# A change to a kernel

A Trainium2 kernel in Tile for eight cores. Each change is traced through the code before it is run; then its result is given, and at the end why.

## The inputs

From the reference program:

~~~python
kernel_name = 'mk_perceiver_d1_seqx_r4_ec94cd'
~~~

The reference program's inputs, by name, type and shape, before any split over the cores:

~~~text
x: bfloat16 [4, 64, 256]
ctx_1024: bfloat16 [4, 1024, 256]
L0_xattn_Wq: bfloat16 [256, 1024]
L0_xattn_Wk: bfloat16 [256, 1024]
L0_xattn_Wv: bfloat16 [256, 1024]
L0_xattn_Wo: bfloat16 [1024, 256]
L0_xattn_bo: bfloat16 [256]
L0_attn_Wq: bfloat16 [256, 256]
L0_attn_Wk: bfloat16 [256, 256]
L0_attn_Wv: bfloat16 [256, 256]
L0_attn_rel_bias_table: bfloat16 [1023, 16]
L0_attn_ln_gamma: bfloat16 [256]
L0_attn_ln_beta: bfloat16 [256]
L0_ffn_Wq: bfloat16 [16, 256, 16]
L0_ffn_Wk: bfloat16 [16, 256, 16]
L0_ffn_Wv: bfloat16 [16, 256, 16]
L0_ffn_gate_W: bfloat16 [256, 8]
L0_ffn_W1: bfloat16 [8, 256, 1024]
L0_ffn_b1: bfloat16 [8, 1024]
L0_ffn_W2: bfloat16 [8, 1024, 256]
L0_ffn_b2: bfloat16 [8, 256]
L0_ffn_ln1_g: bfloat16 [256]
L0_ffn_ln1_b: bfloat16 [256]
L0_ffn_ln2_g: bfloat16 [256]
L0_ffn_ln2_b: bfloat16 [256]
~~~

## The kernel

This version passes the check below.

~~~python
from concourse import mybir
import concourse.bass as bass
BF = mybir.dt.bfloat16
F = mybir.dt.float32
FR = mybir.dt.float32r
ACT = mybir.ActivationFunctionType
OP = mybir.AluOpType
AX = mybir.AxisListType
ET = mybir.EngineType
GROUPS = [list(range(8))]
def input_shard_spec():
    ab = ("core_a", "core_b")
    return {
        "x": (ab, None, None),
        "ctx_1024": (ab, None, None),
        "L0_xattn_Wq": (None, "hbm"),
        "L0_xattn_Wk": (None, "hbm"),
        "L0_xattn_Wv": (None, "hbm"),
        "L0_xattn_Wo": ("hbm", None),
    }
def kernel(tc, ins, outs):
    nc = tc.nc
    V, S, G, T = nc.vector, nc.scalar, nc.gpsimd, nc.tensor
    S.preload_act_table_set("natural_log_exp_and_others")
    with tc.sbuf_pool(name="w", bufs=1) as wp, tc.sbuf_pool(name="a", bufs=1) as ap_, tc.sbuf_pool(name="r", bufs=2) as rp, \
            tc.manual_schedule(engines={ET.PE, ET.Activation, ET.DVE, ET.SP}):
        def wt(shape, dt, name):
            return wp.tile(shape, dt, name=name)
        def at(shape, dt, name):
            return ap_.tile(shape, dt, name=name)
        def rt(shape, dt, name):
            return rp.tile(shape, dt, name=name)
        ld = nc.sync.dma_start
        x_sb = wt([64, 256], BF, "x_sb")
        ld(x_sb[:], ins["x"][0])
        wk = wt([128, 2, 512], BF, "wk")
        ld(wk[:], ins["L0_xattn_Wk"].rearrange("(k p) f -> p k f", p=128))
        wq = wt([128, 2, 512], BF, "wq")
        ld(wq[:], ins["L0_xattn_Wq"].rearrange("(k p) f -> p k f", p=128))
        cv = ins["ctx_1024"][0].rearrange("(t p) d -> p t d", p=128)
        ctx = []
        for q in range(2):
            c_ = wt([128, 4, 256], BF, f"ctx{q}")
            ld(c_[:], cv[:, 4 * q:4 * q + 4])
            ctx.append(c_)
        wv = wt([128, 2, 512], BF, "wv")
        ld(wv[:], ins["L0_xattn_Wv"].rearrange("(k p) f -> p k f", p=128))
        wo = wt([128, 4, 256], BF, "wo")
        ld(wo[:], ins["L0_xattn_Wo"].rearrange("(k p) f -> p k f", p=128))
        def bcast_row(name, nm, n=64):
            t = wt([n, 256], BF, nm)
            ld(t[:], bass.AP(tensor=ins[name], offset=0, ap=[[0, n], [1, 256]]))
            return t
        bo = bcast_row("L0_xattn_bo", "bo")
        waT = []
        for nm in ("q", "k", "v"):
            t = wt([128, 2, 256], BF, "wa" + nm)
            ld(t[:], ins["L0_attn_W" + nm].rearrange("(k p) f -> p k f", p=128))
            waT.append(t)
        brow = wt([64, 64, 16], BF, "brow")
        ld(brow[:].rearrange("p i h -> p (i h)"), bass.AP(tensor=ins["L0_attn_rel_bias_table"], offset=0, ap=[[16, 64], [1, 1024]]))
        ag, ab = bcast_row("L0_attn_ln_gamma", "ag"), bcast_row("L0_attn_ln_beta", "ab")
        wf = []
        for nm in ("q", "k", "v"):
            t = wt([128, 2, 16, 16], BF, "wf" + nm)
            for k in range(2):
                ld(t[:, k], ins["L0_ffn_W" + nm][:, k * 128:(k + 1) * 128, :].rearrange("h p f -> p h f"))
            wf.append(t)
        onesb = wt([128, 512], BF, "onesb")
        V.memset(onesb[:], 1.0)
        ones = wt([128, 128], F, "ones")
        V.memset(ones[:], 1.0)
        eps = wt([128, 1], F, "eps")
        V.memset(eps[:], 1e-5)
        zf = wt([128, 288], F, "zf")
        V.memset(zf[:], 0.0)
        idb = wt([128, 128], BF, "idb")
        G.affine_select(out=idb[:], in_=onesb[:, 0:128], pattern=[[-1, 128]], compare_op=OP.is_equal, fill=0.0, base=0, channel_multiplier=1)
        pv = nc.vector.partition_id()
        par = pv % 2
        pb = (pv // 2) * 2
        ps_ = nc.scalar.partition_id()
        spar = ps_ % 2
        def stats(src):
            n = src.shape[0]
            bn = rt([64, 6], F, "bn")
            V.bn_stats(bn[0:n], src)
            mv = rt([64, 2], F, "mv")
            V.bn_aggr(mv[0:n], bn[0:n])
            lv = rt([64, 1], F, "lv")
            S.activation(lv[0:n], mv[0:n, 1:2], ACT.Ln, bias=eps[0:n], scale=1.0)
            rs = rt([64, 1], F, "rs")
            S.activation(rs[0:n], lv[0:n], ACT.Exp, scale=-0.5)
            return mv[0:n, 0:1], rs[0:n]
        part = at([64, 256], F, "part")
        xb = at([64, 256], F, "xb")
        with tc.psum_pool(name="psS", bufs=2) as pS, tc.psum_pool(name="psT", bufs=2) as pT, tc.psum_pool(name="psM", bufs=1) as pM:
            scr = pS.tile([128, 1024], F, name="s")
            def warm(n, w=512):
                for i in range(n):
                    T.matmul(scr[:, 0:w], onesb[:, 0:128], onesb[:, 0:w], start=True, stop=True)
            warm(6)
            wkp = pT.tile([128, 4, 256], BF, name="t")
            for c in range(4):
                for k in range(2):
                    T.transpose(wkp[:, c, k * 128:(k + 1) * 128], wk[:, k, c * 128:(c + 1) * 128], idb[:])
            mu, rs = stats(x_sb[:])
            xn = at([64, 256], BF, "xn")
            V.tensor_scalar(xn[:], x_sb[:], mu, rs, op0=OP.subtract, op1=OP.mult)
            xnp = pT.tile([128, 2, 64], BF, name="t")
            for k in range(2):
                T.transpose(xnp[:, k], xn[:, k * 128:(k + 1) * 128], idb[0:64, 0:64])
            wkT = [at([128, 2, 256], BF, f"wkT{h}") for h in range(2)]
            S.copy(wkT[0][:], wkp[:, 0:2])
            xnT = at([128, 2, 64], BF, "xnT")
            V.tensor_copy(xnT[:], xnp[:])
            V.tensor_copy(wkT[1][:], wkp[:, 2:4])
            qp = pM.tile([128, 4, 64], F, name="m0")
            for c in range(4):
                for k in range(2):
                    T.matmul(qp[:, c], wq[:, k, c * 128:(c + 1) * 128], xnT[:, k], start=(k == 0), stop=(k == 1))
            qT = at([128, 4, 64], BF, "qT")
            S.activation(qT[:], qp[:], ACT.Copy, scale=0.125)
            warm(2)
            QT = [at([128, 2, 128], BF, f"QT{t}") for t in range(4)]
            Qp = [pS.tile([128, 4, 2, 2, 64], F, name="s")]
            def qk(t):
                pr, h = t // 2, t % 2
                for c in range(2):
                    for k in range(2):
                        T.matmul(Qp[0][:, t, k, c], wkT[h][64 * pr:64 * pr + 64, c, k * 128:(k + 1) * 128], qT[64 * pr:64 * pr + 64, 2 * h + c], start=True, stop=True)
            def qev(t, eng):
                eng(QT[t][:], Qp[0][:, t].rearrange("p k c i -> p k (c i)"))
            ctxT = [[at([128, 512], BF, f"ctxT{q}{k}") for k in range(2)] for q in range(2)]
            ctp = {}
            def ctx_tr(q):
                ps = pT.tile([128, 2, 4, 128], BF, name="t")
                for k in range(2):
                    for t in range(4):
                        T.transpose(ps[:, k, t], ctx[q][:, t, k * 128:(k + 1) * 128], idb[:])
                ctp[q] = ps
            def ctx_ev(q, k, eng):
                eng(ctxT[q][k][:], ctp[q][:, k].rearrange("p a b -> p (a b)"))
            sps, P, sm, Pn, PTp, PT = {}, {}, {}, {}, {}, {}
            def sim(t, q):
                if q == 0:
                    sps[t] = pS.tile([128, 1024], F, name="s")
                for k in range(2):
                    T.matmul(sps[t][:, q * 512:(q + 1) * 512], QT[t][:, k], ctxT[q][k][:], start=(k == 0), stop=(k == 1))
            def mxe(t):
                nm = rt([128, 1], F, "nm")
                V.tensor_reduce(nm[:], sps[t][:], axis=AX.X, op=OP.max, negate=True)
                P[t] = rt([128, 1024], BF, "P")
                sm[t] = rt([128, 1], F, "sm")
                S.activation(P[t][:], sps[t][:], ACT.Exp, bias=nm[:], scale=1.0, accum_out=sm[t][:])
            def norm(t):
                ri = rt([128, 1], F, "ri")
                V.reciprocal(ri[:], sm[t][:])
                Pn[t] = rt([128, 1024], BF, "Pn")
                V.tensor_scalar(Pn[t][:], P[t][:], ri[:], None, op0=OP.mult)
            def tr(t):
                PTp[t] = pT.tile([128, 8, 128], BF, name="t")
                for j in range(8):
                    T.transpose(PTp[t][:, j], Pn[t][:, j * 128:(j + 1) * 128], idb[:])
                PT[t] = [rt([128, 4, 128], BF, f"PT{q}") for q in range(2)]
            def pev(t, q):
                (S.copy if q else V.tensor_copy)(PT[t][q][:], PTp[t][:, 4 * q:4 * q + 4])
            ZT = [at([128, 2, 128], BF, f"ZT{t}") for t in range(4)]
            zps = {}
            def zmm(t):
                zps[t] = pM.tile([128, 2, 128], F, name=f"m{t % 2}")
                for j in range(8):
                    for k in range(2):
                        T.matmul(zps[t][:, k], ctx[j // 4][:, j % 4, k * 128:(k + 1) * 128], PT[t][j // 4][:, j % 4], start=(j == 0 and k == 0), stop=(j == 7), skip_group_check=True)
            oT = [at([128, 2, 64], BF, f"oT{h}") for h in range(2)]
            ops = {}
            def out(pr, h):
                t = 2 * pr + h
                for c in range(2):
                    hd = 2 * (2 * h + c) + pr
                    for k in range(2):
                        T.matmul(ops[0][64 * pr:64 * pr + 64, h, c], wv[:, k, hd * 64:(hd + 1) * 64], ZT[t][:, k, c * 64:c * 64 + 64], start=(k == 0), stop=(k == 1))
            qk(0)
            qk(1)
            ctx_tr(0)
            qk(2)
            qk(3)
            qev(0, V.tensor_copy)
            qev(1, S.copy)
            ctx_ev(0, 0, V.tensor_copy)
            ctx_ev(0, 1, S.copy)
            ctx_tr(1)
            warm(2)
            sim(0, 0)
            qev(2, V.tensor_copy)
            ctx_ev(1, 0, V.tensor_copy)
            ctx_ev(1, 1, S.copy)
            qev(3, S.copy)
            sim(0, 1)
            sim(1, 0)
            sim(1, 1)
            mxe(0)
            mxe(1)
            norm(0)
            tr(0)
            pev(0, 0)
            pev(0, 1)
            sim(2, 0)
            sim(2, 1)
            norm(1)
            tr(1)
            zmm(0)
            mxe(2)
            pev(1, 0)
            pev(1, 1)
            S.copy(ZT[0][:], zps[0][:])
            sim(3, 0)
            sim(3, 1)
            zmm(1)
            mxe(3)
            norm(2)
            tr(2)
            pev(2, 0)
            pev(2, 1)
            S.copy(ZT[1][:], zps[1][:])
            zmm(2)
            norm(3)
            tr(3)
            pev(3, 0)
            pev(3, 1)
            S.copy(ZT[2][:], zps[2][:])
            ops[0] = pS.tile([128, 2, 2, 64], F, name="s")
            out(0, 0)
            out(0, 1)
            out(1, 0)
            V.tensor_copy(oT[0][:], ops[0][:, 0])
            S.copy(oT[1][0:64], ops[0][0:64, 1])
            zmm(3)
            V.tensor_copy(ZT[3][:, 0], zps[3][:, 0])
            S.copy(ZT[3][:, 1], zps[3][:, 1])
            yp = pM.tile([64, 256], F, name="m0")
            for c in range(2):
                T.matmul(yp[:], oT[0][:, c], wo[:, c], start=(c == 0), stop=False)
            out(1, 1)
            V.tensor_copy(oT[1][64:128], ops[0][64:128, 1])
            for c in range(2):
                T.matmul(yp[:], oT[1][:, c], wo[:, 2 + c], start=False, stop=(c == 1))
            G.tensor_tensor(xb[:], x_sb[:], bo[:], op=OP.add)
            G.tensor_scalar(xb[:], xb[:], 0.5, None, op0=OP.mult)
            V.tensor_tensor(part[:], yp[:], xb[:], op=OP.add)
        every = at([64, 8, 256], F, "every")
        with tc.collective(replica_groups=GROUPS, shared_outs=[every[:]], sems=1) as cc:
            (recv,) = cc.sems
            inc = cc.remote_dma_broadcast_einops(every[:], part[:], remote_sem=recv, repeat="R p f -> S p R f")
            cc.wait_inc(recv, inc, acquire=[every[:]])
        W1 = [wt([128, 2, 1024], BF, f"W1_{e}") for e in range(8)]
        W2 = [wt([128, 8, 256], BF, f"W2_{e}") for e in range(8)]
        def ldW1(e):
            ld(W1[e][:], ins["L0_ffn_W1"][e].rearrange("(k p) f -> p k f", p=128))
        def ldW2(e):
            ld(W2[e][:], ins["L0_ffn_W2"][e].rearrange("(k p) f -> p k f", p=128))
        gate = wt([128, 2, 8], BF, "gate")
        ld(gate[:], ins["L0_ffn_gate_W"].rearrange("(k p) e -> p k e", p=128))
        g1, b1r = bcast_row("L0_ffn_ln1_g", "g1", 32), bcast_row("L0_ffn_ln1_b", "b1r", 32)
        g2, b2r = bcast_row("L0_ffn_ln2_g", "g2", 32), bcast_row("L0_ffn_ln2_b", "b2r", 32)
        eb1 = wt([16, 4, 128], BF, "eb1")
        ld(eb1[:], ins["L0_ffn_b1"].rearrange("(a b) (t p) -> (b t) a p", b=2, p=128))
        eb2 = wt([8, 256], BF, "eb2")
        ld(eb2[:], ins["L0_ffn_b2"][:, :])
        for e in range(2):
            ldW1(e)
        gdum = wt([1, 4], F, "gdum")
        ld(gdum[:], part[0:1, 0:4])
        for e in range(2, 8):
            ldW1(e)
        for e in range(8):
            ldW2(e)
        def asel(out, in_, pattern, base, cm, op=OP.is_equal, fill=0.0):
            G.affine_select(out=out, in_=in_, pattern=pattern, compare_op=op, fill=fill, base=base, channel_multiplier=cm)
        idf = wt([128, 128], F, "idf")
        asel(idf[:], ones[:], [[-1, 128]], 0, 1)
        idr = wt([128, 128], FR, "idr")
        G.tensor_copy(idr[:], idf[:])
        m4 = wt([128, 4], F, "m4")
        G.memset(m4[:], 0.0)
        for b in range(2):
            asel(m4[64 * b:64 * b + 64], ones[64 * b:64 * b + 64, 0:4], [[-16, 4]], 0, 1, op=OP.is_ge)
            asel(m4[64 * b:64 * b + 64], m4[64 * b:64 * b + 64], [[16, 4]], 15, -1, op=OP.is_ge)
        qzB, qzC, vblks = [], [], []
        for e in range(2):
            t = wt([128, 2, 64], FR, f"qzB{e}")
            G.tensor_copy(t[:].rearrange("p a b -> p (a b)"), zf[:, 0:128])
            qzB.append(t)
            t = wt([128, 4, 32], FR, f"qzC{e}")
            G.tensor_copy(t[:].rearrange("p a b -> p (a b)"), zf[:, 0:128])
            qzC.append(t)
        for st_ in range(2):
            vb = wt([128, 8, 2, 18], FR, f"vblk{st_}")
            G.tensor_copy(vb[:].rearrange("p a b c -> p (a b c)"), zf[:])
            for b in range(2):
                G.tensor_copy(vb[64 * b:64 * b + 64, :, b, 16:18], ones[64 * b:64 * b + 64, 0:16].rearrange("p (a b) -> p a b", a=8))
            vblks.append(vb)
        Bfr = wt([128, 8, 64], FR, "Bfr")
        arev = wt([64, 2, 64], BF, "arev")
        asel(arev[:], onesb[0:64, 0:128].rearrange("p (a b) -> p a b", a=2), [[0, 2], [1, 64]], -63, 1)
        WF = [t[:].rearrange("p k h f -> p k (h f)") for t in wf]
        negm2 = wt([128, 96], BF, "negm2")
        G.memset(negm2[:], 0.0)
        for b in range(4):
            asel(negm2[32 * b:32 * b + 32], negm2[32 * b:32 * b + 32], [[-1, 96]], 32, 1, op=OP.is_ge, fill=-1e30)
        sel16 = wt([16, 16, 32], BF, "sel16")
        asel(sel16[:], onesb[0:16].rearrange("p (a b) -> p a b", a=16), [[-1, 16], [0, 32]], 0, 1)
        sel2 = wt([8, 8, 32], BF, "sel2")
        asel(sel2[:], onesb[0:8, 0:256].rearrange("p (a b) -> p a b", a=8), [[-1, 8], [0, 32]], 0, 1)
        istk = wt([128, 32], FR, "istk")
        bm = wt([128, 4], F, "bm")
        for b in range(4):
            asel(istk[32 * b:32 * b + 32], ones[32 * b:32 * b + 32, 0:32], [[-1, 32]], 0, 1)
        asel(bm[:], ones[:, 0:4], [[-32, 4]], 0, 1, op=OP.is_ge)
        asel(bm[:], bm[:], [[32, 4]], 31, -1, op=OP.is_ge)
        with tc.psum_pool(name="psB", bufs=7) as pB, tc.psum_pool(name="psW", bufs=1) as pW:
            def pt(shape, dt=F):
                return pB.tile(shape, dt, name="b")
            scr = pW.tile([128, 512], F, name="scr")
            def warm(n, w=512):
                for i in range(n):
                    T.matmul(scr[:, 0:w], onesb[:, 0:128], onesb[:, 0:w], start=True, stop=True)
            WA = []
            for i, t in enumerate(waT):
                ps = pt([128, 2, 256], BF)
                for k in range(2):
                    for e in range(2):
                        T.transpose(ps[:, k, e * 128:(e + 1) * 128], t[:, e, k * 128:(k + 1) * 128], idb[:])
                w = wt([128, 2, 256], BF, f"WA{i}")
                S.copy(w[:], ps[:])
                WA.append(w[:])
            for q in range(2):
                ps = pt([128, 32, 16])
                T.matmul(ps[:].rearrange("p i h -> p (i h)"), arev[:].rearrange("p a b -> p (a b)"), brow[:, 32 * q:32 * q + 32].rearrange("p i h -> p (i h)"), start=True, stop=True)
                for b in range(2):
                    (S.copy if q else V.tensor_copy)(Bfr[64 * b:64 * b + 64, :, 32 * q:32 * q + 32], ps[64 * b:64 * b + 64].rearrange("p i (a b) -> p a b i", b=2)[:, :, b])
            warm(6)
            negm = wt([128, 64], BF, "negm")
            selp = wt([64, 32], FR, "selp")
            V.tensor_copy(negm[:], negm2[:, bass.ds(32 - 32 * par, 64)])
            V.tensor_copy(selp[:], idf[0:64, bass.ds(32 * par, 32)])
            x1 = at([64, 256], F, "x1")
            V.tensor_tensor(x1[:], every[:, bass.ds(pb, 1)].rearrange("p a f -> p (a f)"), every[:, bass.ds(pb + 1, 1)].rearrange("p a f -> p (a f)"), op=OP.add)
            def project(src, W, qz, own):
                ps = pt([128, 2, 64], FR)
                for k in range(2):
                    T.transpose(ps[:, k], src[:, k * 128:(k + 1) * 128], idr[0:64, 0:64])
                xh = rt([128, 2, 64], BF, "xh")
                V.tensor_copy(xh[:], ps[:])
                xl = rt([128, 2, 64], BF, "xl")
                V.tensor_tensor(xl[:], ps[:], xh[:], op=OP.subtract)
                kxs, kq = [], []
                for e in range(2):
                    kq.append(pt([128, 2, 64]))
                for w in (1, 0):
                    for e in range(2):
                        for x_ in (xh, xl):
                            for k in range(2):
                                T.matmul(kq[e][:, w], W[w][:, k, e * 128:(e + 1) * 128], x_[:, k], start=(k == 0 and x_ is xh), stop=(k == 1 and x_ is xl))
                for e in range(2):
                    kx = rt([128, 4, 64], FR, f"kx{e}")
                    V.tensor_tensor(kx[:], kq[e][:, 1].unsqueeze(1).broadcast_to([128, 4, 64]), m4[:].unsqueeze(2).broadcast_to([128, 4, 64]), op=OP.mult)
                    kxs.append(kx)
                    for s in range(2):
                        if own:
                            S.copy(qz[e][64 * s:64 * s + 64, 2 * e + s], kq[e][64 * s:64 * s + 64, 0, bass.ds(32 * spar, 32)])
                        else:
                            S.copy(qz[e][64 * s:64 * s + 64, s], kq[e][64 * s:64 * s + 64, 0])
                return kxs, (xh, xl)
            def values(xT, W, vblk):
                vp = pt([128, 256])
                for x_ in xT:
                    for k in range(2):
                        for b in range(2):
                            T.matmul(vp[64 * b:64 * b + 64], x_[:, k], W[2][:, k], start=(k == 0 and x_ is xT[0]), stop=(k == 1 and x_ is xT[1]))
                vv = vp[:].rearrange("p (a b f) -> p a b f", a=8, b=2)
                for b in range(2):
                    S.copy(vblk[64 * b:64 * b + 64, :, b, 0:16], vv[64 * b:64 * b + 64, :, b, :])
            def softmax_un(sp, n):
                m = rt([128, n], F, "mx")
                V.tensor_reduce(m[:], sp[:], axis=AX.X, op=OP.max)
                sc = rt([128, n, 64], F, "sc")
                V.tensor_tensor(sc[:], sp[:], m[:].unsqueeze(2).broadcast_to([128, n, 64]), op=OP.subtract)
                pe = rt([128, n * 64], FR, "pe")
                S.activation(pe[:], sc[:].rearrange("p a b -> p (a b)"), ACT.Exp, scale=0.0625)
                return pe
            def ln_apply(os_, n, gam, res, out):
                mu, rs = stats(os_)
                tmp = rt([64, 256], F, "lt")
                V.scalar_tensor_tensor(tmp[0:n], os_, mu, gam, op0=OP.subtract, op1=OP.mult)
                V.scalar_tensor_tensor(out, tmp[0:n], rs, res, op0=OP.mult, op1=OP.add)
            mu, rs = stats(x1[:])
            xn1 = at([64, 256], FR, "xn1")
            V.tensor_scalar(xn1[:], x1[:], mu, rs, op0=OP.subtract, op1=OP.mult)
            x1b = at([64, 256], F, "x1b")
            G.tensor_tensor(x1b[:], x1[:], ab[:], op=OP.add)
            kxs, xT = project(xn1, WA, qzB, False)
            sp = []
            for e in range(2):
                p = pt([128, 4, 64])
                T.matmul(p[:].rearrange("p a b -> p (a b)"), qzB[e][:].rearrange("p a b -> p (a b)"), kxs[e][:].rearrange("p a b -> p (a b)"), start=True, stop=True)
                sp.append(p)
            values(xT, WA, vblks[0])
            vblk = vblks[0]
            ob = pt([64, 8, 2, 18])
            for a in range(8):
                T.matmul(ob[:, a].rearrange("p b f -> p (b f)"), Bfr[:, a], vblk[:, a].rearrange("p b f -> p (b f)"), start=True, stop=True)
            pes = [softmax_un(sp[e], 4) for e in range(2)]
            obs = at([64, 16, 16], F, "obs")
            o = pt([64, 8, 2, 18])
            for e in range(2):
                tp = pt([128, 2, 128], FR)
                for c in range(2):
                    T.transpose(tp[:, c], pes[e][:, c * 128:(c + 1) * 128], idr[:])
                pT_ = rt([128, 2, 128], FR, "pT")
                (S.copy if e == 0 else V.tensor_copy)(pT_[:], tp[:])
                if e == 0:
                    S.copy(obs[:], ob[:].rearrange("p a b f -> p (a b) f")[:, :, 0:16])
                for s in range(2):
                    for c in range(2):
                        a = 4 * e + 2 * s + c
                        T.matmul(o[:, a].rearrange("p b f -> p (b f)"), pT_[:, c, s * 64:(s + 1) * 64], vblk[:, a].rearrange("p b f -> p (b f)"), start=True, stop=True)
            o16 = o[:].rearrange("p a b f -> p (a b) f")
            ri = at([64, 16], F, "riB")
            V.reciprocal(ri[:], o16[:, :, 16])
            os_ = at([64, 256], F, "osB")
            os3 = os_[:].rearrange("p (a b) -> p a b", a=16)
            V.tensor_tensor(os3, o16[:, :, 0:16], ri[:].unsqueeze(2).broadcast_to([64, 16, 16]), op=OP.mult)
            V.tensor_tensor(os3, os3, obs[:], op=OP.add)
            x2 = at([64, 256], F, "x2")
            ln_apply(os_[:], 64, ag[:], x1b[:], x2[:])
            mu, rs = stats(x2[:])
            xr = [at([64, 256], FR, f"xr{i}") for i in range(2)]
            n2 = xr[1]
            V.tensor_scalar(n2[:], x2[:], mu, rs, op0=OP.subtract, op1=OP.mult)
            G.tensor_copy(xr[0][:], x2[:])
        with tc.psum_pool(name="psC", bufs=4) as pB, tc.psum_pool(name="psH", bufs=1) as pH:
            def pt(shape, dt=F):
                return pB.tile(shape, dt, name="b")
            hps = [pH.tile([128, 2, 8, 32], F, name=f"h{i}") for i in range(4)]
            for i in range(4):
                T.matmul(hps[i][:].rearrange("p a b c -> p (a b c)"), eb1[:, i], sel16[:].rearrange("p a b -> p (a b)"), start=True, stop=False, skip_group_check=True)
            kxs, xT = project(n2, WF, qzC, True)
            sp = pt([128, 4, 64])
            spf = sp[:].rearrange("p a b -> p (a b)")
            T.matmul(sp[:], idb[:], negm[:].unsqueeze(1).broadcast_to([128, 4, 64]), start=True, stop=False)
            for e in range(2):
                T.matmul(spf, qzC[e][:].rearrange("p a b -> p (a b)"), kxs[e][:].rearrange("p a b -> p (a b)"), start=False, stop=(e == 1))
            vblk = vblks[1]
            values(xT, WF, vblk)
            pe = softmax_un(sp, 4)
            own = pt([32, 2, 256])
            for i in range(2):
                T.matmul(own[:, i], selp[:], xr[i][:], start=True, stop=True)
            owns = at([32, 2, 256], F, "owns")
            S.copy(owns[:], own[:])
            n2b = at([32, 256], F, "n2b")
            G.tensor_tensor(n2b[:], owns[:, 1], b1r[:], op=OP.add)
            xb2 = at([32, 256], F, "xb2")
            G.tensor_tensor(xb2[:], owns[:, 0], b2r[:], op=OP.add)
            o = pt([32, 8, 2, 18])
            tp = pt([128, 2, 128], FR)
            for c in range(2):
                T.transpose(tp[:, c], pe[:, c * 128:(c + 1) * 128], idr[:])
            pTs = [rt([128, 128], FR, f"pTc{c}") for c in range(2)]
            V.tensor_copy(pTs[0][:], tp[:, 0])
            S.copy(pTs[1][:], tp[:, 1])
            for c in range(2):
                for es in range(4):
                    a = 2 * es + c
                    T.matmul(o[:, a].rearrange("p b f -> p (b f)"), pTs[c][:, es * 32:(es + 1) * 32], vblk[:, a].rearrange("p b f -> p (b f)"), start=True, stop=True)
            o16 = o[:].rearrange("p a b f -> p (a b) f")
            ri = at([32, 16], F, "riC")
            V.reciprocal(ri[:], o16[:, :, 16])
            os_ = at([32, 256], F, "osC")
            V.tensor_tensor(os_[:].rearrange("p (a b) -> p a b", a=16), o16[:, :, 0:16], ri[:].unsqueeze(2).broadcast_to([32, 16, 16]), op=OP.mult)
            y = at([32, 256], F, "y")
            ln_apply(os_[:], 32, g1[:], n2b[:], y[:])
            xy = at([32, 256], F, "xy")
            G.tensor_tensor(xy[:], xb2[:], y[:], op=OP.add)
            yps = pt([128, 2, 32])
            for k in range(2):
                T.transpose(yps[:, k], y[:, k * 128:(k + 1) * 128], idf[0:32, 0:32])
            yT = at([128, 2, 4, 32], BF, "yT")
            V.tensor_copy(yT[:], yps[:].unsqueeze(2).broadcast_to([128, 2, 4, 32]))
            yTl = at([128, 2, 4, 32], BF, "yTl")
            V.tensor_tensor(yTl[:], yps[:].unsqueeze(2).broadcast_to([128, 2, 4, 32]), yT[:], op=OP.subtract)
            o2 = [pt([128, 256]) for g in range(2)]
            def gemm1(e):
                for t in range(8):
                    for k in range(2):
                        T.matmul(hps[e // 2][:, e % 2, t], W1[e][:, k, t * 128:(t + 1) * 128], yT[:, k, 0], start=False, stop=(k == 1 and t == 7 and e % 2 == 1), skip_group_check=True)
            hs = [at([128, 2, 8, 32], BF, f"hs{i}") for i in range(4)]
            def relu(i):
                if i % 2 == 0:
                    S.activation(hs[i][:], hps[i][:], ACT.Relu)
                else:
                    V.tensor_scalar(hs[i][:], hps[i][:], 0.0, None, op0=OP.max)
            def gemm2(g):
                for t in range(8):
                    for c in range(4):
                        e = 4 * g + c
                        T.matmul(o2[g][32 * c:32 * c + 32], hs[e // 2][:, e % 2, t], W2[e][:, t], start=False, stop=(t == 7), skip_group_check=True)
            for g in range(2):
                T.matmul(o2[g][:], sel2[:, 4 * g:4 * g + 4].rearrange("p a b -> p (a b)"), eb2[:], start=True, stop=False, skip_group_check=True)
            gemm1(0)
            lg = pt([128, 8])
            for y_ in (yT, yTl):
                for k in range(2):
                    T.matmul(lg[:], y_[:, k].rearrange("p a b -> p (a b)"), gate[:, k], start=(k == 0 and y_ is yT), stop=(k == 1 and y_ is yTl))
            gemm1(1)
            gemm1(2)
            gemm1(3)
            m8 = at([128, 8], F, "m8")
            ls = at([128, 8], F, "ls")
            V.tensor_copy(ls[:], lg[:])
            V.max(m8[:], ls[:])
            nm1 = at([128, 1], F, "nm1")
            V.tensor_scalar(nm1[:], m8[:, 0:1], -1.0, None, op0=OP.mult)
            ex = at([128, 8], F, "ex")
            S.activation(ex[:], ls[:], ACT.Exp, bias=nm1[:], scale=1.0)
            relu(0)
            gemm1(4)
            gemm1(5)
            wx = at([128, 2, 4], F, "wx")
            den = at([128, 1], F, "den")
            V.scalar_tensor_tensor(wx[:].rearrange("p a b -> p (a b)"), ls[:], m8[:, 1:2], ex[:], op0=OP.is_ge, op1=OP.mult, accum_out=den[:])
            relu(1)
            gemm2(0)
            gemm1(6)
            gemm1(7)
            rd = at([128, 1], F, "rd")
            V.reciprocal(rd[:], den[:])
            wm = at([128, 2, 4], F, "wm")
            V.tensor_tensor(wm[:], wx[:], bm[:].unsqueeze(1).broadcast_to([128, 2, 4]), op=OP.mult)
            wr = at([128, 2], F, "wr")
            V.tensor_reduce(wr[:], wm[:], axis=AX.X, op=OP.add)
            w2 = at([128, 2], F, "w2")
            V.tensor_scalar(w2[:], wr[:], rd[:], None, op0=OP.mult)
            relu(2)
            S.activation(hs[3][:, 0], hps[3][:, 0], ACT.Relu)
            V.tensor_scalar(hs[3][:, 1], hps[3][:, 1], 0.0, None, op0=OP.max)
            os2 = [at([128, 256], FR, f"os2{g}") for g in range(2)]
            S.activation(os2[0][:], o2[0][:], ACT.Identity, scale=w2[:, 0:1])
            gemm2(1)
            V.tensor_scalar(os2[1][:], o2[1][:], w2[:, 1:2], None, op0=OP.mult)
            fp = pt([32, 256])
            for g in range(2):
                T.matmul(fp[:], istk[:], os2[g][:], start=(g == 0), stop=(g == 1))
            fo = at([32, 256], BF, "fo")
            ln_apply(fp[:], 32, g2[:], xy[:], fo[:])
            ev3 = at([32, 8, 256], BF, "ev3")
            with tc.collective(replica_groups=GROUPS, shared_outs=[ev3[:]], sems=1) as cc:
                (recv,) = cc.sems
                inc = cc.remote_dma_broadcast_einops(ev3[:], fo[:], remote_sem=recv, repeat="R p f -> S p R f")
                cc.wait_inc(recv, inc, acquire=[ev3[:]])
            ld(outs[0].rearrange("b (u t) d -> t b u d", u=2), ev3[:].rearrange("p (b u) f -> p b u f", u=2))
~~~

## The check

Each version is built for the chip and then run in the instruction-level simulator with its race detector on. The run must end, and the outputs must be finite and agree with the reference within bounds. A version can fail by a data race, a semaphore race, a deadlock, NaN or inf, wrong values, a read of memory that it has not written, or a refusal by the build. The simulator fills memory that was never written with NaN and refuses most reads of bytes that still belong to an earlier tile. Tile gives a tile its slot at its first write; tiles of one tag take their slots in the order in which the code first writes them, while other ready work may be reordered; a deadlock over slots is found when the kernel is built. The race detector takes semaphore waits and drains, with what follows from them, as order. Queue order serves between TensorE's matmuls and transposes, except in the row-tile case below; on another engine it does not order a compute instruction's write after an earlier compute instruction's read, whatever the distance. It also counts as data races, when nothing orders them, two engines on one PSUM bank and 32-partition quadrant, reads included; two matmuls from different row tiles of one tiling mode into one bank and quadrant; and two Pool instructions in which different Q7 cores both read or both write the same 16 partitions, the cores being counted from each operand's start partition. A wait on an engine's compute instruction covers its earlier compute instructions. Most reads of SBUF or PSUM bytes last written under another tensor's name are refused, padding included.

## Change 1, to the kernel above

~~~diff
--- before.py
+++ after.py
@@ -81,10 +81,11 @@
         pb = (pv // 2) * 2
         ps_ = nc.scalar.partition_id()
         spar = ps_ % 2
-        def stats(src):
+        def stats(src, bn=None):
             n = src.shape[0]
-            bn = rt([64, 6], F, "bn")
-            V.bn_stats(bn[0:n], src)
+            if bn is None:
+                bn = rt([64, 6], F, "bn")
+                V.bn_stats(bn[0:n], src)
             mv = rt([64, 2], F, "mv")
             V.bn_aggr(mv[0:n], bn[0:n])
             lv = rt([64, 1], F, "lv")
@@ -94,53 +95,73 @@
             return mv[0:n, 0:1], rs[0:n]
         part = at([64, 256], F, "part")
         xb = at([64, 256], F, "xb")
-        with tc.psum_pool(name="psS", bufs=2) as pS, tc.psum_pool(name="psT", bufs=2) as pT, tc.psum_pool(name="psM", bufs=1) as pM:
-            scr = pS.tile([128, 1024], F, name="s")
+        QT = [at([128, 2, 128], BF, f"QT{t}") for t in range(4)]
+        ctxT = [[at([128, 512], BF, f"ctxT{q}{k}") for k in range(2)] for q in range(2)]
+        with tc.psum_pool(name="psU", bufs=8) as pU:
+            def ut(shape, dt=F):
+                return pU.tile(shape, dt, name="u")
+            scr = ut([128, 512])
             def warm(n, w=512):
                 for i in range(n):
                     T.matmul(scr[:, 0:w], onesb[:, 0:128], onesb[:, 0:w], start=True, stop=True)
             warm(6)
-            wkp = pT.tile([128, 4, 256], BF, name="t")
-            for c in range(4):
-                for k in range(2):
-                    T.transpose(wkp[:, c, k * 128:(k + 1) * 128], wk[:, k, c * 128:(c + 1) * 128], idb[:])
+            wkp = [ut([128, 2, 256], BF) for h in range(2)]
+            def wk_tr(h):
+                for c in range(2):
+                    for k in range(2):
+                        T.transpose(wkp[h][:, c, k * 128:(k + 1) * 128], wk[:, k, (2 * h + c) * 128:(2 * h + c + 1) * 128], idb[:])
+            wk_tr(0)
             mu, rs = stats(x_sb[:])
             xn = at([64, 256], BF, "xn")
             V.tensor_scalar(xn[:], x_sb[:], mu, rs, op0=OP.subtract, op1=OP.mult)
-            xnp = pT.tile([128, 2, 64], BF, name="t")
+            xnp = ut([128, 2, 64], BF)
             for k in range(2):
                 T.transpose(xnp[:, k], xn[:, k * 128:(k + 1) * 128], idb[0:64, 0:64])
+            wk_tr(1)
             wkT = [at([128, 2, 256], BF, f"wkT{h}") for h in range(2)]
-            S.copy(wkT[0][:], wkp[:, 0:2])
+            S.copy(wkT[0][:], wkp[0][:])
             xnT = at([128, 2, 64], BF, "xnT")
             V.tensor_copy(xnT[:], xnp[:])
-            V.tensor_copy(wkT[1][:], wkp[:, 2:4])
-            qp = pM.tile([128, 4, 64], F, name="m0")
+            V.tensor_copy(wkT[1][:], wkp[1][:])
+            qp = ut([128, 4, 64])
             for c in range(4):
                 for k in range(2):
                     T.matmul(qp[:, c], wq[:, k, c * 128:(c + 1) * 128], xnT[:, k], start=(k == 0), stop=(k == 1))
             qT = at([128, 4, 64], BF, "qT")
             S.activation(qT[:], qp[:], ACT.Copy, scale=0.125)
-            warm(2)
-            QT = [at([128, 2, 128], BF, f"QT{t}") for t in range(4)]
-            Qp = [pS.tile([128, 4, 2, 2, 64], F, name="s")]
+            warm(1)
+            Qp = [ut([128, 2, 2, 2, 64]) for pr in range(2)]
+            ctp = {}
             def qk(t):
                 pr, h = t // 2, t % 2
                 for c in range(2):
                     for k in range(2):
-                        T.matmul(Qp[0][:, t, k, c], wkT[h][64 * pr:64 * pr + 64, c, k * 128:(k + 1) * 128], qT[64 * pr:64 * pr + 64, 2 * h + c], start=True, stop=True)
+                        T.matmul(Qp[pr][:, h, k, c], wkT[h][64 * pr:64 * pr + 64, c, k * 128:(k + 1) * 128], qT[64 * pr:64 * pr + 64, 2 * h + c], start=True, stop=True)
             def qev(t, eng):
-                eng(QT[t][:], Qp[0][:, t].rearrange("p k c i -> p k (c i)"))
-            ctxT = [[at([128, 512], BF, f"ctxT{q}{k}") for k in range(2)] for q in range(2)]
-            ctp = {}
-            def ctx_tr(q):
-                ps = pT.tile([128, 2, 4, 128], BF, name="t")
-                for k in range(2):
-                    for t in range(4):
-                        T.transpose(ps[:, k, t], ctx[q][:, t, k * 128:(k + 1) * 128], idb[:])
-                ctp[q] = ps
+                eng(QT[t][:], Qp[t // 2][:, t % 2].rearrange("p k c i -> p k (c i)"))
+            def ctx_tr(q, k):
+                ctp[q, k] = ut([128, 4, 128], BF)
+                for t in range(4):
+                    T.transpose(ctp[q, k][:, t], ctx[q][:, t, k * 128:(k + 1) * 128], idb[:])
             def ctx_ev(q, k, eng):
-                eng(ctxT[q][k][:], ctp[q][:, k].rearrange("p a b -> p (a b)"))
+                eng(ctxT[q][k][:], ctp[q, k][:].rearrange("p a b -> p (a b)"))
+            qk(0)
+            qk(1)
+            ctx_tr(0, 0)
+            ctx_tr(0, 1)
+            qk(2)
+            qk(3)
+            ctx_tr(1, 0)
+            ctx_tr(1, 1)
+            qev(0, V.tensor_copy)
+            ctx_ev(0, 0, V.tensor_copy)
+            ctx_ev(0, 1, S.copy)
+            ctx_ev(1, 0, V.tensor_copy)
+            qev(1, S.copy)
+            ctx_ev(1, 1, S.copy)
+            qev(2, V.tensor_copy)
+            qev(3, V.tensor_copy)
+        with tc.psum_pool(name="psT", bufs=2) as pT, tc.psum_pool(name="psM", bufs=1) as pM, tc.psum_pool(name="psS", bufs=2) as pS:
             sps, P, sm, Pn, PTp, PT = {}, {}, {}, {}, {}, {}
             def sim(t, q):
                 if q == 0:
@@ -159,13 +180,13 @@
                 Pn[t] = rt([128, 1024], BF, "Pn")
                 V.tensor_scalar(Pn[t][:], P[t][:], ri[:], None, op0=OP.mult)
             def tr(t):
-                PTp[t] = pT.tile([128, 8, 128], BF, name="t")
+                PTp[t] = [pT.tile([128, 4, 128], BF, name="t") for q in range(2)]
                 for j in range(8):
-                    T.transpose(PTp[t][:, j], Pn[t][:, j * 128:(j + 1) * 128], idb[:])
+                    T.transpose(PTp[t][j // 4][:, j % 4], Pn[t][:, j * 128:(j + 1) * 128], idb[:])
                 PT[t] = [rt([128, 4, 128], BF, f"PT{q}") for q in range(2)]
             def pev(t, q):
-                (S.copy if q else V.tensor_copy)(PT[t][q][:], PTp[t][:, 4 * q:4 * q + 4])
-            ZT = [at([128, 2, 128], BF, f"ZT{t}") for t in range(4)]
+                (S.copy if q else V.tensor_copy)(PT[t][q][:], PTp[t][q][:])
+            ZT = [at([128, 2, 128], BF, f"ZT{t}") for t in range(3)]
             zps = {}
             def zmm(t):
                 zps[t] = pM.tile([128, 2, 128], F, name=f"m{t % 2}")
@@ -174,28 +195,12 @@
                         T.matmul(zps[t][:, k], ctx[j // 4][:, j % 4, k * 128:(k + 1) * 128], PT[t][j // 4][:, j % 4], start=(j == 0 and k == 0), stop=(j == 7), skip_group_check=True)
             oT = [at([128, 2, 64], BF, f"oT{h}") for h in range(2)]
             ops = {}
-            def out(pr, h):
-                t = 2 * pr + h
+            def out(pr, h, z):
                 for c in range(2):
                     hd = 2 * (2 * h + c) + pr
                     for k in range(2):
-                        T.matmul(ops[0][64 * pr:64 * pr + 64, h, c], wv[:, k, hd * 64:(hd + 1) * 64], ZT[t][:, k, c * 64:c * 64 + 64], start=(k == 0), stop=(k == 1))
-            qk(0)
-            qk(1)
-            ctx_tr(0)
-            qk(2)
-            qk(3)
-            qev(0, V.tensor_copy)
-            qev(1, S.copy)
-            ctx_ev(0, 0, V.tensor_copy)
-            ctx_ev(0, 1, S.copy)
-            ctx_tr(1)
-            warm(2)
+                        T.matmul(ops[0][64 * pr:64 * pr + 64, h, c], wv[:, k, hd * 64:(hd + 1) * 64], z(k)[:, c * 64:c * 64 + 64], start=(k == 0), stop=(k == 1))
             sim(0, 0)
-            qev(2, V.tensor_copy)
-            ctx_ev(1, 0, V.tensor_copy)
-            ctx_ev(1, 1, S.copy)
-            qev(3, S.copy)
             sim(0, 1)
             sim(1, 0)
             sim(1, 1)
@@ -203,45 +208,50 @@
             mxe(1)
             norm(0)
             tr(0)
-            pev(0, 0)
-            pev(0, 1)
             sim(2, 0)
             sim(2, 1)
             norm(1)
+            pev(0, 0)
+            pev(0, 1)
             tr(1)
-            zmm(0)
+            sim(3, 0)
+            sim(3, 1)
             mxe(2)
             pev(1, 0)
             pev(1, 1)
+            zmm(0)
+            mxe(3)
             S.copy(ZT[0][:], zps[0][:])
-            sim(3, 0)
-            sim(3, 1)
+            norm(2)
             zmm(1)
-            mxe(3)
-            norm(2)
             tr(2)
+            norm(3)
             pev(2, 0)
             pev(2, 1)
+            tr(3)
             S.copy(ZT[1][:], zps[1][:])
             zmm(2)
-            norm(3)
-            tr(3)
             pev(3, 0)
             pev(3, 1)
-            S.copy(ZT[2][:], zps[2][:])
             ops[0] = pS.tile([128, 2, 2, 64], F, name="s")
-            out(0, 0)
-            out(0, 1)
-            out(1, 0)
-            V.tensor_copy(oT[0][:], ops[0][:, 0])
+            z3 = [pM.tile([128, 128], F, name="m1"), pS.tile([128, 128], F, name="s")]
+            ZT3 = [at([128, 128], BF, f"ZT3{k}") for k in range(2)]
+            for k in range(2):
+                for j in range(8):
+                    T.matmul(z3[k][:], ctx[j // 4][:, j % 4, k * 128:(k + 1) * 128], PT[3][j // 4][:, j % 4], start=(j == 0), stop=(j == 7))
+                if k == 0:
+                    S.copy(ZT[2][:], zps[2][:])
+                    out(0, 0, lambda k: ZT[0][:, k])
+                    out(0, 1, lambda k: ZT[1][:, k])
+                    out(1, 0, lambda k: ZT[2][:, k])
+                    S.copy(ZT3[0][:], z3[0][:])
+            V.tensor_copy(ZT3[1][:], z3[1][:])
+            S.copy(oT[0][:], ops[0][:, 0])
             S.copy(oT[1][0:64], ops[0][0:64, 1])
-            zmm(3)
-            V.tensor_copy(ZT[3][:, 0], zps[3][:, 0])
-            S.copy(ZT[3][:, 1], zps[3][:, 1])
+            out(1, 1, lambda k: ZT3[k][:])
             yp = pM.tile([64, 256], F, name="m0")
             for c in range(2):
                 T.matmul(yp[:], oT[0][:, c], wo[:, c], start=(c == 0), stop=False)
-            out(1, 1)
             V.tensor_copy(oT[1][64:128], ops[0][64:128, 1])
             for c in range(2):
                 T.matmul(yp[:], oT[1][:, c], wo[:, 2 + c], start=False, stop=(c == 1))
@@ -340,13 +350,9 @@
                 for b in range(2):
                     (S.copy if q else V.tensor_copy)(Bfr[64 * b:64 * b + 64, :, 32 * q:32 * q + 32], ps[64 * b:64 * b + 64].rearrange("p i (a b) -> p a b i", b=2)[:, :, b])
             warm(6)
-            negm = wt([128, 64], BF, "negm")
-            selp = wt([64, 32], FR, "selp")
-            V.tensor_copy(negm[:], negm2[:, bass.ds(32 - 32 * par, 64)])
-            V.tensor_copy(selp[:], idf[0:64, bass.ds(32 * par, 32)])
             x1 = at([64, 256], F, "x1")
             V.tensor_tensor(x1[:], every[:, bass.ds(pb, 1)].rearrange("p a f -> p (a f)"), every[:, bass.ds(pb + 1, 1)].rearrange("p a f -> p (a f)"), op=OP.add)
-            def project(src, W, qz, own):
+            def project(src, W, qz, own, vblk):
                 ps = pt([128, 2, 64], FR)
                 for k in range(2):
                     T.transpose(ps[:, k], src[:, k * 128:(k + 1) * 128], idr[0:64, 0:64])
@@ -354,33 +360,31 @@
                 V.tensor_copy(xh[:], ps[:])
                 xl = rt([128, 2, 64], BF, "xl")
                 V.tensor_tensor(xl[:], ps[:], xh[:], op=OP.subtract)
-                kxs, kq = [], []
-                for e in range(2):
-                    kq.append(pt([128, 2, 64]))
-                for w in (1, 0):
+                kq = [[pt([128, 64]) for w in range(2)] for e in range(2)]
+                for x_ in (xh, xl):
                     for e in range(2):
-                        for x_ in (xh, xl):
+                        for w in (1, 0):
                             for k in range(2):
-                                T.matmul(kq[e][:, w], W[w][:, k, e * 128:(e + 1) * 128], x_[:, k], start=(k == 0 and x_ is xh), stop=(k == 1 and x_ is xl))
+                                T.matmul(kq[e][w][:], W[w][:, k, e * 128:(e + 1) * 128], x_[:, k], start=(k == 0 and x_ is xh), stop=(k == 1 and x_ is xl))
+                kxs = []
                 for e in range(2):
                     kx = rt([128, 4, 64], FR, f"kx{e}")
-                    V.tensor_tensor(kx[:], kq[e][:, 1].unsqueeze(1).broadcast_to([128, 4, 64]), m4[:].unsqueeze(2).broadcast_to([128, 4, 64]), op=OP.mult)
+                    V.tensor_tensor(kx[:], kq[e][1][:].unsqueeze(1).broadcast_to([128, 4, 64]), m4[:].unsqueeze(2).broadcast_to([128, 4, 64]), op=OP.mult)
                     kxs.append(kx)
                     for s in range(2):
                         if own:
-                            S.copy(qz[e][64 * s:64 * s + 64, 2 * e + s], kq[e][64 * s:64 * s + 64, 0, bass.ds(32 * spar, 32)])
+                            S.copy(qz[e][64 * s:64 * s + 64, 2 * e + s], kq[e][0][64 * s:64 * s + 64, bass.ds(32 * spar, 32)])
                         else:
-                            S.copy(qz[e][64 * s:64 * s + 64, s], kq[e][64 * s:64 * s + 64, 0])
-                return kxs, (xh, xl)
-            def values(xT, W, vblk):
+                            S.copy(qz[e][64 * s:64 * s + 64, s], kq[e][0][64 * s:64 * s + 64])
                 vp = pt([128, 256])
-                for x_ in xT:
+                for x_ in (xh, xl):
                     for k in range(2):
                         for b in range(2):
-                            T.matmul(vp[64 * b:64 * b + 64], x_[:, k], W[2][:, k], start=(k == 0 and x_ is xT[0]), stop=(k == 1 and x_ is xT[1]))
+                            T.matmul(vp[64 * b:64 * b + 64], x_[:, k], W[2][:, k], start=(k == 0 and x_ is xh), stop=(k == 1 and x_ is xl))
                 vv = vp[:].rearrange("p (a b f) -> p a b f", a=8, b=2)
                 for b in range(2):
                     S.copy(vblk[64 * b:64 * b + 64, :, b, 0:16], vv[64 * b:64 * b + 64, :, b, :])
+                return kxs
             def softmax_un(sp, n):
                 m = rt([128, n], F, "mx")
                 V.tensor_reduce(m[:], sp[:], axis=AX.X, op=OP.max)
@@ -389,51 +393,59 @@
                 pe = rt([128, n * 64], FR, "pe")
                 S.activation(pe[:], sc[:].rearrange("p a b -> p (a b)"), ACT.Exp, scale=0.0625)
                 return pe
-            def ln_apply(os_, n, gam, res, out):
-                mu, rs = stats(os_)
+            def ln_apply(os_, n, gam, res, out, bn=None):
+                mu, rs = stats(os_, bn)
                 tmp = rt([64, 256], F, "lt")
                 V.scalar_tensor_tensor(tmp[0:n], os_, mu, gam, op0=OP.subtract, op1=OP.mult)
                 V.scalar_tensor_tensor(out, tmp[0:n], rs, res, op0=OP.mult, op1=OP.add)
             mu, rs = stats(x1[:])
             xn1 = at([64, 256], FR, "xn1")
             V.tensor_scalar(xn1[:], x1[:], mu, rs, op0=OP.subtract, op1=OP.mult)
+            negm = wt([128, 64], BF, "negm")
+            selp = wt([64, 32], FR, "selp")
+            V.tensor_copy(negm[:], negm2[:, bass.ds(32 - 32 * par, 64)])
+            V.tensor_copy(selp[:], idf[0:64, bass.ds(32 * par, 32)])
             x1b = at([64, 256], F, "x1b")
             G.tensor_tensor(x1b[:], x1[:], ab[:], op=OP.add)
-            kxs, xT = project(xn1, WA, qzB, False)
+            vblk = vblks[0]
+            kxs = project(xn1, WA, qzB, False, vblk)
             sp = []
             for e in range(2):
                 p = pt([128, 4, 64])
                 T.matmul(p[:].rearrange("p a b -> p (a b)"), qzB[e][:].rearrange("p a b -> p (a b)"), kxs[e][:].rearrange("p a b -> p (a b)"), start=True, stop=True)
                 sp.append(p)
-            values(xT, WA, vblks[0])
-            vblk = vblks[0]
             ob = pt([64, 8, 2, 18])
             for a in range(8):
                 T.matmul(ob[:, a].rearrange("p b f -> p (b f)"), Bfr[:, a], vblk[:, a].rearrange("p b f -> p (b f)"), start=True, stop=True)
-            pes = [softmax_un(sp[e], 4) for e in range(2)]
             obs = at([64, 16, 16], F, "obs")
-            o = pt([64, 8, 2, 18])
+            pes = []
+            for e in range(2):
+                pes.append(softmax_un(sp[e], 4))
+                if e == 0:
+                    S.copy(obs[:], ob[:].rearrange("p a b f -> p (a b) f")[:, :, 0:16])
+            os_ = at([64, 256], F, "osB")
+            os3 = os_[:].rearrange("p (a b) -> p a b", a=16)
+            bn2 = at([64, 2, 6], F, "bn2")
             for e in range(2):
                 tp = pt([128, 2, 128], FR)
                 for c in range(2):
                     T.transpose(tp[:, c], pes[e][:, c * 128:(c + 1) * 128], idr[:])
                 pT_ = rt([128, 2, 128], FR, "pT")
-                (S.copy if e == 0 else V.tensor_copy)(pT_[:], tp[:])
-                if e == 0:
-                    S.copy(obs[:], ob[:].rearrange("p a b f -> p (a b) f")[:, :, 0:16])
+                (V.tensor_copy if e == 0 else S.copy)(pT_[:], tp[:])
+                o = pt([64, 4, 2, 18])
                 for s in range(2):
                     for c in range(2):
-                        a = 4 * e + 2 * s + c
-                        T.matmul(o[:, a].rearrange("p b f -> p (b f)"), pT_[:, c, s * 64:(s + 1) * 64], vblk[:, a].rearrange("p b f -> p (b f)"), start=True, stop=True)
-            o16 = o[:].rearrange("p a b f -> p (a b) f")
-            ri = at([64, 16], F, "riB")
-            V.reciprocal(ri[:], o16[:, :, 16])
-            os_ = at([64, 256], F, "osB")
-            os3 = os_[:].rearrange("p (a b) -> p a b", a=16)
-            V.tensor_tensor(os3, o16[:, :, 0:16], ri[:].unsqueeze(2).broadcast_to([64, 16, 16]), op=OP.mult)
-            V.tensor_tensor(os3, os3, obs[:], op=OP.add)
+                        a = 2 * s + c
+                        T.matmul(o[:, a].rearrange("p b f -> p (b f)"), pT_[:, c, s * 64:(s + 1) * 64], vblk[:, 4 * e + a].rearrange("p b f -> p (b f)"), start=True, stop=True)
+                o16 = o[:].rearrange("p a b f -> p (a b) f")
+                oh = os3[:, 8 * e:8 * e + 8]
+                ri = rt([64, 8], F, "riB")
+                V.reciprocal(ri[:], o16[:, :, 16])
+                V.tensor_tensor(oh, o16[:, :, 0:16], ri[:].unsqueeze(2).broadcast_to([64, 8, 16]), op=OP.mult)
+                V.tensor_tensor(oh, oh, obs[:, 8 * e:8 * e + 8], op=OP.add)
+                V.bn_stats(bn2[:, e], os_[:, 128 * e:128 * e + 128])
             x2 = at([64, 256], F, "x2")
-            ln_apply(os_[:], 64, ag[:], x1b[:], x2[:])
+            ln_apply(os_[:], 64, ag[:], x1b[:], x2[:], bn2)
             mu, rs = stats(x2[:])
             xr = [at([64, 256], FR, f"xr{i}") for i in range(2)]
             n2 = xr[1]
@@ -445,18 +457,17 @@
             hps = [pH.tile([128, 2, 8, 32], F, name=f"h{i}") for i in range(4)]
             for i in range(4):
                 T.matmul(hps[i][:].rearrange("p a b c -> p (a b c)"), eb1[:, i], sel16[:].rearrange("p a b -> p (a b)"), start=True, stop=False, skip_group_check=True)
-            kxs, xT = project(n2, WF, qzC, True)
+            vblk = vblks[1]
+            kxs = project(n2, WF, qzC, True, vblk)
             sp = pt([128, 4, 64])
             spf = sp[:].rearrange("p a b -> p (a b)")
             T.matmul(sp[:], idb[:], negm[:].unsqueeze(1).broadcast_to([128, 4, 64]), start=True, stop=False)
             for e in range(2):
                 T.matmul(spf, qzC[e][:].rearrange("p a b -> p (a b)"), kxs[e][:].rearrange("p a b -> p (a b)"), start=False, stop=(e == 1))
-            vblk = vblks[1]
-            values(xT, WF, vblk)
-            pe = softmax_un(sp, 4)
             own = pt([32, 2, 256])
             for i in range(2):
                 T.matmul(own[:, i], selp[:], xr[i][:], start=True, stop=True)
+            pe = softmax_un(sp, 4)
             owns = at([32, 2, 256], F, "owns")
             S.copy(owns[:], own[:])
             n2b = at([32, 256], F, "n2b")
@@ -464,12 +475,12 @@
             xb2 = at([32, 256], F, "xb2")
             G.tensor_tensor(xb2[:], owns[:, 0], b2r[:], op=OP.add)
             o = pt([32, 8, 2, 18])
-            tp = pt([128, 2, 128], FR)
+            tp = [pt([128, 128], FR) for c in range(2)]
             for c in range(2):
-                T.transpose(tp[:, c], pe[:, c * 128:(c + 1) * 128], idr[:])
+                T.transpose(tp[c][:], pe[:, c * 128:(c + 1) * 128], idr[:])
             pTs = [rt([128, 128], FR, f"pTc{c}") for c in range(2)]
-            V.tensor_copy(pTs[0][:], tp[:, 0])
-            S.copy(pTs[1][:], tp[:, 1])
+            V.tensor_copy(pTs[0][:], tp[0][:])
+            S.copy(pTs[1][:], tp[1][:])
             for c in range(2):
                 for es in range(4):
                     a = 2 * es + c
@@ -513,9 +524,8 @@
             for y_ in (yT, yTl):
                 for k in range(2):
                     T.matmul(lg[:], y_[:, k].rearrange("p a b -> p (a b)"), gate[:, k], start=(k == 0 and y_ is yT), stop=(k == 1 and y_ is yTl))
-            gemm1(1)
-            gemm1(2)
-            gemm1(3)
+            for e in range(1, 8):
+                gemm1(e)
             m8 = at([128, 8], F, "m8")
             ls = at([128, 8], F, "ls")
             V.tensor_copy(ls[:], lg[:])
@@ -525,15 +535,11 @@
             ex = at([128, 8], F, "ex")
             S.activation(ex[:], ls[:], ACT.Exp, bias=nm1[:], scale=1.0)
             relu(0)
-            gemm1(4)
-            gemm1(5)
             wx = at([128, 2, 4], F, "wx")
             den = at([128, 1], F, "den")
             V.scalar_tensor_tensor(wx[:].rearrange("p a b -> p (a b)"), ls[:], m8[:, 1:2], ex[:], op0=OP.is_ge, op1=OP.mult, accum_out=den[:])
             relu(1)
             gemm2(0)
-            gemm1(6)
-            gemm1(7)
             rd = at([128, 1], F, "rd")
             V.reciprocal(rd[:], den[:])
             wm = at([128, 2, 4], F, "wm")
@@ -543,11 +549,10 @@
             w2 = at([128, 2], F, "w2")
             V.tensor_scalar(w2[:], wr[:], rd[:], None, op0=OP.mult)
             relu(2)
-            S.activation(hs[3][:, 0], hps[3][:, 0], ACT.Relu)
-            V.tensor_scalar(hs[3][:, 1], hps[3][:, 1], 0.0, None, op0=OP.max)
+            relu(3)
+            gemm2(1)
             os2 = [at([128, 256], FR, f"os2{g}") for g in range(2)]
             S.activation(os2[0][:], o2[0][:], ACT.Identity, scale=w2[:, 0:1])
-            gemm2(1)
             V.tensor_scalar(os2[1][:], o2[1][:], w2[:, 1:2], None, op0=OP.mult)
             fp = pt([32, 256])
             for g in range(2):
~~~

### Trace

1. Hunks in order.
- `stats` takes an optional `bn` and then skips `bn_stats`.
- QT and ctxT move up.
- The first PSUM block becomes pool psU (tag u, 8 one-bank slots), holding scr, two wkp, xnp, qp, two Qp and four ctp.
- A second block opens psT (tag t, 2), psM (m0, m1) and psS (tag s, 2).
- PTp splits in two, ZT[3] becomes ZT3[0..1], `out` takes a getter, and the sim/mxe/norm/tr/pev/zmm calls are reordered.
- negm and selp move after xn1.
- `project` uses four kq tiles of `[128, 64]` and absorbs `values`.
- The o of the psB part splits per e, with bn2 `[64, 2, 6]`.
- tp in psC splits, `softmax_un` comes after own, all gemm1 calls come before the relus, and gemm2(1) precedes os2[0].

2. psU space and slots. scr is 512*4 = 2048 bytes, and `Qp` is 2*2*2*64*4 = 2048 bytes, so each takes one bank; the BF tiles are 1 KiB padded to a bank. First writes run: scr, wkp0, xnp, wkp1, qp, Qp0, ctp00, ctp01, Qp1, ctp10, ctp11. Do the ninth to eleventh wait on anything later? Qp1 needs a free slot; scr's last use is `warm(1)`, before qk(0). ctp10 and ctp11 need two more from wkp0, xnp, wkp1 and qp, whose readers (`S.copy(wkT[0][:], wkp[0][:])`, the xnT copy, the wkT[1] copy and the qT activation) all stand earlier. Every wait points backwards.

3. Row tiles. `wkT[h][64 * pr:64 * pr + 64, ...]` places pr=0 on rows 0-63 and pr=1 on rows 64-127. Can both write one bank? `Qp[pr]` gives each pr its own tile: t=0,1 write Qp0, t=2,3 write Qp1. A reused bank that held K=64 xnp transposes would have been read out by `V.tensor_copy(xnT[:], xnp[:])`, which qp, qT and hence qk depend on. scr's matmuls use all 128 rows, another mode. No conflict.

4. Index check. wkp[h] takes wk columns (2h+c)*128, the same as the old `wkp[:, 2h:2h+2]`. qev(3) reads Qp[1][:,1], written by qk(3) with h=1. ctp[q,k] is fully written by four transposes before its copy. V and S both read Qp0 (qev(0), qev(1)); they are accesses to one tensor's bank by two engines, which Tile serializes. The values match.

5. Second block banks: 2 (t) + 2 (m0, m1) + 2*2 (s, 4 KiB) = 8. Tag s: sps0, sps1, sps2 (needs exp 0), sps3 (needs exp 1), then ops. Is z3[1] written before ops? The k=0 trip writes z3[0] in m1, then `out(0, 0, ...)` writes ops, then k=1 writes z3[1]. The slots come from mxe(2) and mxe(3), both earlier. Tag m0: zmm(0), zmm(2) after the ZT[0] copy, yp after the ZT[2] copy. Tag m1: zmm(1), z3[0] after the ZT[1] copy. All the releases precede.

6. Tag t: tr(0) takes both slots; tr(1) follows pev(0,0) and pev(0,1); tr(2) follows pev(1,*); tr(3) follows pev(2,*). SBUF tags with two slots: P[2] needs norm(0), P[3] needs norm(1), both earlier; Pn[2] needs tr(0), Pn[3] needs tr(1); PT of t=2 needs zmm(0), PT of t=3 needs zmm(1). Each is earlier in the code.

7. Cross-engine cycle in that schedule? PE: sim0, sim1, tr0, sim2, tr1, sim3, zmm0, zmm1, tr2, tr3, zmm2, z3[0], out x3, z3[1], out(1,1). ACT: exp0, exp1, pev01, exp2, pev11, exp3, ZT0, pev21, ZT1, pev31, ZT2, ZT3[0]. DVE: max0, max1, norm0, norm1, pev00, max2, pev10, max3, norm2, norm3, pev20, pev30, ZT3[1]. tr1 needs pev01 and pev00; those need tr0. max3 needs sim3, after tr1. norm3 needs exp3. out(1,0) needs the ZT2 copy, which needs only zmm2. Every dependency goes back in program order, so no cycle is possible.

8. Tail of attention. `out(1, 1, lambda k: ZT3[k][:])` writes ops[64:128, h=1]; earlier ACT reads of ops finish first through the same-tensor bank rule. Its start clears bits only in quadrants 2-3, where (1,0) is already complete. z3[0] and z3[1] are separate banks, so `start=(j == 0)` in each clears nothing of the other. yp accumulates oT[0] then oT[1], all of whose halves are written. Sound.

9. `project` in psB, 7 slots. Order: WA0-2, two bias tiles, ps, kq01, kq00, kq11, kq10, vp, sp0, sp1, ob, tp, o, tp, o. Live tiles never exceed what earlier evacuations release; for example sp1 can take ps after xl. The kq groups now interleave xh over all four before xl. Would a start clear another's bits? Each kq has its own tile, and the Trainium skill's PSUM page limits a clear to one 2 KiB bank, so open groups survive.

10. `project` in psC, 4 slots, with ps and four kq. Does kq10 deadlock? ps, kq01, kq00 and kq11 fill four; kq10's xh matmul waits for ps. ps is released after `xl` is computed by V from ps and xh, with no dependence on PE's later work. It proceeds. Then vp takes kq01 (after kx0), sp kq00, own kq11, tp0 kq10, tp1 vp, o sp, yps own, o2 pair tp0/tp1, lg o, fp yps. `o = pt([32, 8, 2, 18])` is called early but written after tp0 and tp1, by which time softmax has read sp. It closes.

11. negm and selp are written by V before psC reads them. S reads `kq[e][0][64 * s:64 * s + 64, bass.ds(32 * spar, 32)]`, a `[64, 32]` region matching its destination.

12. Split o: a=2s+c pairs with vblk 4e+a; oh covers heads 8e..8e+7, matching a*2+b. `ri` `[64, 8]` broadcasts to 16. bn_stats covers 128 columns twice, giving bn2 two equal-count records; `bn[0:n]` is `[64, 2, 6]`, twelve values per partition for bn_aggr to combine. The Trainium skill does not say how bn_aggr takes several records; the format of six per chunk fits a combining instruction, and equal counts leave the mean and variance unchanged.

13. Experts. All gemm1 calls precede relu(0); hps tiles are four separate banks, seeded by the eb1 matmuls. gemm2(0) needs hs0 and hs1; gemm2(1) needs hs2 and hs3 from relu(2), relu(3). os2[0] reads o2[0] after gemm2(0), while gemm2(1) writes another bank. No value changes.

14. Weighing. SBUF growth is a few dozen bytes. The riskiest new access is kq10's first write in four slots, closed by the xl subtraction releasing ps; next is the two-record bn_aggr. No fault was found, so a pass is forecast.

Verdict before the run: it passes the check (chance of passing: 88 in 100).

### Result

The version passed the check.

## Why change 1 passed

A near version read memory that it had not written, or went out of bounds:

~~~text
concourse.bass_interp.WorkerFailure: Worker process crashed during simulation: 1 (exit code 1), 2 (exit code 1), 3 (exit code 1), 4 (exit code 1), 5 (exit code 1), 6 (exit code 1), 7 (exit code 1), 8 (exit code 1)
Worker 1 raised RuntimeError: Attempt to read data for sbuf tensor hs0_919 (id: 186) accessed memory that's uninitialized
(The other workers' errors are in this exception's `raised`, and on stderr.)
~~~

From that version to this one:

~~~diff
--- before.py
+++ after.py
@@ -527,6 +527,4 @@
             for e in range(1, 8):
                 gemm1(e)
-            gemm2(0)
-            gemm2(1)
             m8 = at([128, 8], F, "m8")
             ls = at([128, 8], F, "ls")
@@ -542,4 +540,5 @@
             V.scalar_tensor_tensor(wx[:].rearrange("p a b -> p (a b)"), ls[:], m8[:, 1:2], ex[:], op0=OP.is_ge, op1=OP.mult, accum_out=den[:])
             relu(1)
+            gemm2(0)
             rd = at([128, 1], F, "rd")
             V.reciprocal(rd[:], den[:])
@@ -552,4 +551,5 @@
             relu(2)
             relu(3)
+            gemm2(1)
             os2 = [at([128, 256], FR, f"os2{g}") for g in range(2)]
             S.activation(os2[0][:], o2[0][:], ACT.Identity, scale=w2[:, 0:1])
~~~

Change 1 regroups the expert block: every `gemm1(e)` now stands before the first relu, and `gemm2(1)` moves ahead of the `os2[0]` activation, directly behind `relu(3)`. It could break most easily at the first read of `hs`. `gemm2(g)` takes `hs[e // 2]` with `e = 4 * g + c`, so `gemm2(0)` reads hs0 and hs1, and `gemm2(1)` reads hs2 and hs3. Only `relu(i)`, through `hs[i]`, writes these tiles. In the passing version `relu(0)` and `relu(1)` stand before `gemm2(0)`, and `relu(2)` and `relu(3)` before `gemm2(1)`.

The near version issued both gemm2 calls straight after the gemm1 loop. Its message names `hs0_919` as "uninitialized", and hs0 is the first hs tile that `gemm2(0)` reads. The hunks that differ delete the early pair and place each call behind its relus.

The deciding rule comes from the code order and the message: Tile makes a read wait only for writes traced before it, so a relu written later in the code does not hold an earlier gemm2 back. The accumulators stay sound too: o2 is seeded by the sel2 matmul, and `os2[0]` reads `o2[0]` after `gemm2(0)`.

On a chip. No chip run of this version is shown, and a pass in the simulator leaves that open.

The trace in hindsight. The forecast was right. Step 13 bears on the deciding place: it names hs0 and hs1 for `gemm2(0)`, and hs2 and hs3 for `gemm2(1)`, but it does not quote that the relus precede each call, and step 14 puts the main risk elsewhere. Step 2 is false in "the BF tiles are 1 KiB padded to a bank": xnp is 2*64*2 = 256 bytes, while wkp and ctp are 1024; one bank each still holds. Step 12 rested on a guess about `bn_aggr` with two records; the passing result settles that for the simulator. The slot waits of steps 2, 5, 6, 9 and 10 recount correctly, and the build settles that they form no deadlock.

To carry over. When matmul calls are regrouped around activations, list for each call the tiles it reads and check that every writer stands earlier in the code, since Tile orders a read only after writes already traced.
